# A change to a kernel

A Trainium2 kernel in raw Bass. Each change is traced through the code before it is run; then its result is given, and at the end why.

## The inputs

From the reference program:

~~~python
kernel_name = 'mk_xattn_ffn_d4_seqx_r8_16f22b'
~~~

The reference program's inputs, by name, type and shape:

~~~text
x: float32 [32, 128, 128]
ctx_1024: float32 [32, 128, 128]
mask_BxS2_ff1: float32 [32, 128]
mask_1x1xSxS2_bk0: bool [1, 1, 128, 128]
L0_xattn_Wq: float32 [128, 128]
L0_xattn_bq: float32 [128]
L0_xattn_Wk: float32 [128, 128]
L0_xattn_bk: float32 [128]
L0_xattn_Wv: float32 [128, 128]
L0_xattn_bv: float32 [128]
L0_xattn_Wo: float32 [128, 128]
L0_xattn_bo: float32 [128]
L0_ffn_gate_W: float32 [8, 128]
L0_ffn_expert_W: float32 [8, 128, 128]
L0_ffn_out_W: float32 [128, 128]
L1_xattn_wq: float32 [128, 128]
L1_xattn_wk: float32 [128, 128]
L1_xattn_wv: float32 [128, 128]
L1_xattn_ln_gamma: float32 [128]
L1_xattn_ln_beta: float32 [128]
L1_xattn_dense_w: float32 [128, 128]
L1_xattn_dense_b: float32 [128]
L1_ffn_Wg: float32 [8, 128]
L1_ffn_W1: float32 [8, 128, 512]
L1_ffn_b1: float32 [8, 512]
L1_ffn_W2: float32 [8, 512, 128]
L1_ffn_b2: float32 [8, 128]
L2_xattn_W_q: float32 [128, 128]
L2_xattn_b_q: float32 [128]
L2_xattn_W_k: float32 [128, 128]
L2_xattn_b_k: float32 [128]
L2_xattn_W_v: float32 [128, 128]
L2_xattn_b_v: float32 [128]
L2_xattn_W_o: float32 [128, 128]
L2_xattn_b_o: float32 [128]
L2_ffn_centroid: float32 [8, 128]
L2_ffn_Wg: float32 [8, 128, 342]
L2_ffn_bg: float32 [8, 342]
L2_ffn_W1: float32 [8, 128, 342]
L2_ffn_b1: float32 [8, 342]
L2_ffn_W2: float32 [8, 342, 128]
L2_ffn_b2: float32 [8, 128]
L3_xattn_Wq: float32 [1024, 128]
L3_xattn_bq: float32 [1024]
L3_xattn_Wk: float32 [1024, 128]
L3_xattn_bk: float32 [1024]
L3_xattn_Wv: float32 [1024, 128]
L3_xattn_bv: float32 [1024]
L3_xattn_Wo: float32 [128, 1024]
L3_xattn_bo: float32 [128]
L3_ffn_gate_w: float32 [8, 128]
L3_ffn_We: float32 [8, 128, 128]
~~~

## The kernel

This version passes the check below. Parts that the changes do not touch are left out, as marked.

~~~python
from contextlib import ExitStack
import concourse.bass as bass
from concourse import mybir
F32 = mybir.dt.float32
BF16 = mybir.dt.bfloat16
U8 = mybir.dt.uint8
I32 = mybir.dt.int32
ALU = mybir.AluOpType
ACT = mybir.ActivationFunctionType
AX = mybir.AxisListType
P = 128
B = 32
G = 4
NG = B // G
# ... lines 15 to 42 left out
def program(nc, t, out):
    ctx = ExitStack()
    with ctx:
# ... lines 46 to 696 left out
        def linear_attention(phase):
# ... lines 698 to 829 left out
                                              att[g % 2][:, j, :].rearrange("p (h e) -> p h e", h=H)[:, :, 4 * c + e],
                                              ident[:])
                        mm.then_inc(s["ring_ready"], 1)
                def regroup(g):
                    dst = ring_take(pe, ("attT", g))
                    for j in range(G):
                        for c in range(2):
                            ring_copied(pe, ("swap", g, j, c))
                        pe.nop(nofuse=True)
                        for k in range(DH):
                            mm = pe.transpose(dst[:, j * P + k * H:j * P + (k + 1) * H], swap[0:H, j, k, :],
                                              ident[0:H, 0:H])
                    mm.then_inc(s["ring_ready"], 1)
                def output(g):
                    dst = ring_take(pe, ("y", g))
                    pe.matmul(dst, ones[0:1, :], gb[0:1, 2, :].unsqueeze(1).broadcast_to([1, G, P]),
                              start=True, stop=False, skip_group_check=True)
                    ring_copied(pe, ("attT", g))
                    for j in range(G):
                        mm = pe.matmul(dst[:, j * P:(j + 1) * P], attT[:, j * P:(j + 1) * P], w[:, 3, :],
                                       start=False, stop=True, skip_group_check=True)
                    mm.then_inc(s["ring_ready"], 1)
                pe.wait_ge(s["masks_ready"], 1)
                for i in range(-2, NG + 1):
                    if 0 <= i + 1 < NG:
                        if i + 1 == 0:
                            pe.wait_ge(ww_in, 16 * LOADS)
                        project(i + 1)
                    if 0 <= i < NG:
                        turn_q(i)
                    if 0 <= i - 1 < NG:
                        lift(i - 1, 0)
                        lift(i - 1, 1)
                    if 0 <= i < NG:
                        keys_values(i)
                    if 0 <= i - 1 < NG:
                        lift(i - 1, 2)
                        lift(i - 1, 3)
                    if 0 <= i < NG:
                        attend(i)
                    if 0 <= i - 1 < NG:
                        regroup(i - 1)
                    if 0 <= i + 2 < NG:
                        turn(i + 2)
                    if 0 <= i - 1 < NG:
                        output(i - 1)
                barrier(pe, phase)
            def scalar(act):
                def keep_turn(g):
                    src = ring_read(act, ("turn", g))
                    if g >= 1:
                        act.wait_ge(s["proj_ready"], 3 * (g - 1) + 1)
                    act.activation(xnT, src, ACT.Copy).then_inc(emptied(("turn", g)), 1)
                def normed(g):
                    act.wait_ge(s["rs_ready"], g + 1)
                    for i, src in enumerate((Q, K, V)):
                        for j in range(G):
                            c = i * G + j
                            mm = act.activation(proj[g % 2][i][:, j, :], src[:, j * P:(j + 1) * P], ACT.Identity,
                                                bias=nm[g % 2][:, c:c + 1], scale=rs[g % 2][:, c:c + 1])
                        mm.then_inc(s["proj_free"], 1)
                def keep_q(g):
                    src = ring_read(act, ("q", g))
                    act.activation(qT[g % 2], src, ACT.Relu, bias=gcol[:, 1:2], scale=gcol[:, 0:1]
                                   ).then_inc(emptied(("q", g)), 1)
                def keep_swap(g, j, c):
                    src = ring_read(act, ("swap", g, j, c))
                    act.activation(swapped(j, c), src[0:H, :].rearrange("p (e n) -> p e n", e=4), ACT.Copy
                                   ).then_inc(emptied(("swap", g, j, c)), 1)
                def keep_attT(g):
                    src = ring_read(act, ("attT", g))
                    act.activation(attT.rearrange("p (j h k) -> p j k h", j=G, h=H),
                                   src.rearrange("p (j k h) -> p j k h", j=G, h=H), ACT.Copy
                                   ).then_inc(emptied(("attT", g)), 1)
                def normed_y(g):
                    act.wait_ge(s["yrs_ready"], g + 1)
                    src = ring_read(act, ("y", g))
                    for j in range(G):
                        mm = act.activation(y[g % 2][:, j, :], src[:, j * P:(j + 1) * P], ACT.Identity,
                                            bias=nmy[g % 2][:, j:j + 1], scale=rsy[g % 2][:, j:j + 1])
# ... lines 910 to 921 stand in the diff
                    if 0 <= i - 1 < NG:
                        keep_attT(i - 1)
                    if 0 <= i + 2 < NG:
                        keep_turn(i + 2)
                barrier(act, phase)
            def vector(dve):
                def normed(g):
                    if g >= 1:
                        ring_read(dve, ("turn", g - 1))
                    for j in range(G):
                        n = g * G + j
                        mm = dve.tensor_scalar(xn[:, j, :], x[:, n, :], mean[:, n:n + 1], rstd[:, n:n + 1],
                                               ALU.subtract, ALU.mult)
                    mm.then_inc(s["xn_ready"], 1)
                def moments(g):
                    for i, src in enumerate((Q, K, V)):
                        dve.wait_ge(s["proj_ready"], 3 * g + i + 1)
                        for j in range(G):
                            dve.bn_stats(bn[:, i * G + j, :], src[:, j * P:(j + 1) * P])
                    dve.drain()
                    for c in range(3 * G):
                        dve.bn_aggr(agg[g % 2][:, c, :], bn[:, c, :])
                    dve.drain()
                    dve.tensor_scalar(ve[g % 2], agg[g % 2][:, :, 1], EPS_1, None, ALU.add).then_inc(s["var_ready"], 1)
                def finish_k(g):
                    dve.wait_ge(s["kg_ready"], g + 1)
                    k = proj[g % 2][1]
                    dve.tensor_scalar(k, k, 0.0, EPS_K, ALU.max, ALU.add).then_inc(s["k_final"], 1)
                def finish_q(g):
                    ring_copied(dve, ("q", g))
                    dve.tensor_scalar(qT[g % 2], qT[g % 2], EPS_K, None, ALU.add).then_inc(s["qT_ready"], 1)
                def keep_swap(g, j, c):
                    src = ring_read(dve, ("swap", g, j, c))
                    dve.tensor_copy(swapped(j, c), src[0:H, :].rearrange("p (e n) -> p e n", e=4)
                                    ).then_inc(emptied(("swap", g, j, c)), 1)
                def mask_kv(g):
                    for c in range(2):
                        src = ring_read(dve, ("kv", g, c))
                        dve.tensor_tensor(kvx[g % 2][:, 2 * c:2 * c + 2, :],
                                          src[:, 0:2 * KW].rearrange("p (a k) -> p a k", a=2),
                                          block_mask.unsqueeze(1).broadcast_to([P, 2, KW]), ALU.mult
                                          ).then_inc(emptied(("kv", g, c)), 1)
                    dve.drain().then_inc(s["kv_masked"], 1)
                def normalise(g):
                    views = []
                    for c in range(2):
                        src = ring_read(dve, ("att", g, c))
                        views.append(src[:, 0:2 * KW].rearrange("p (a k) -> p a k", a=2))
                        dve.tensor_scalar(den[:, 2 * c:2 * c + 2, :], views[c][:, :, P:KW], EPS_K, None, ALU.add)
                    dve.drain()
                    dve.reciprocal(den, den)
                    dve.drain()
                    for c in range(2):
                        for a in range(2):
                            j = 2 * c + a
                            mm = dve.tensor_tensor(att[g % 2][:, j, :].rearrange("p (h e) -> p h e", h=H),
                                                   views[c][:, a, 0:P].rearrange("p (h e) -> p h e", h=H),
                                                   den[:, j, :].unsqueeze(2).broadcast_to([P, H, DH]), ALU.mult)
                        mm.then_inc(emptied(("att", g, c)), 1)
                    dve.drain().then_inc(s["att_normed"], 1)
                def moments_y(g):
                    src = ring_read(dve, ("y", g))
                    for j in range(G):
                        dve.bn_stats(bny[:, j, :], src[:, j * P:(j + 1) * P])
                    dve.drain()
                    for j in range(G):
                        dve.bn_aggr(aggy[g % 2][:, j, :], bny[:, j, :])
                    dve.drain()
                    dve.tensor_scalar(vey[g % 2], aggy[g % 2][:, :, 1], EPS_1, None, ALU.add
                                      ).then_inc(s["yvar_ready"], 1)
                def residual(g):
                    dve.wait_ge(s["yg_ready"], g + 1)
                    dve.wait_ge(s["xb_ready"], g + 1)
                    dve.tensor_tensor(x[:, g * G:(g + 1) * G, :], xb[g % 2], y[g % 2], ALU.add).then_inc(s["x_done"], 1)
                    dve.drain()
                    stats_of(dve, g * G, bnx, aggx).then_inc(s["stats_ready"], 1)
                normed(0)
                for i in range(-2, NG + 2):
                    if 0 <= i - 2 < NG:
                        moments_y(i - 2)
                    if 0 <= i + 1 < NG:
                        moments(i + 1)
                    if 0 <= i < NG:
                        finish_k(i)
                        finish_q(i)
                    if 0 <= i - 1 < NG:
                        keep_swap(i - 1, 1, 1)
                    if 0 <= i < NG:
                        mask_kv(i)
                    if 0 <= i - 1 < NG:
                        keep_swap(i - 1, 3, 1)
                    if 1 <= i + 2 < NG:
                        normed(i + 2)
                    if 0 <= i < NG:
                        normalise(i)
                    if 0 <= i - 2 < NG:
                        residual(i - 2)
                barrier(dve, phase)
            def gpsimd(pool):
                def scales(g):
                    pool.wait_ge(s["var_ready"], g + 1)
                    pool.tensor_tensor(rs[g % 2], ve[g % 2], half, ALU.pow)
                    pool.drain()
                    pool.tensor_tensor(nm[g % 2], agg[g % 2][:, :, 0], rs[g % 2], ALU.mult)
                    pool.drain()
                    pool.tensor_scalar(nm[g % 2], nm[g % 2], -1.0, None, ALU.mult).then_inc(s["rs_ready"], 1)
                def affine(g):
                    k, v = proj[g % 2][1:3]
                    em_g, em2_g = (e[:, g * G:(g + 1) * G] for e in (em, em2))
                    pool.wait_ge(s["proj_free"], 3 * g + 2)
                    pool.tensor_tensor(k, k, bc(gb[:, 0, :]), ALU.mult)
                    pool.drain()
                    pool.tensor_tensor(k, k, bc(gb[:, 1, :]), ALU.add).then_inc(s["kg_ready"], 1)
                    pool.wait_ge(s["proj_free"], 3 * g + 3)
                    pool.tensor_tensor(v, v, bc(gb[:, 0, :]), ALU.mult)
                    pool.drain()
                    pool.tensor_tensor(v, v, bc(gb[:, 1, :]), ALU.add)
                    if g >= 2:
                        pool.wait_ge(s["kv_masked"], g - 1)
                    pool.tensor_copy(v_wide[g % 2][:, :, P:KW], em_g.unsqueeze(2).broadcast_to([P, G, H]))
                    pool.drain()
                    pool.tensor_tensor(v_wide[g % 2][:, :, 0:P], v, em2_g.unsqueeze(2).broadcast_to([P, G, P]),
                                       ALU.mult).then_inc(s["v_ready"], 1)
                def scales_y(g):
                    pool.wait_ge(s["yvar_ready"], g + 1)
                    pool.tensor_tensor(rsy[g % 2], vey[g % 2], neg_half[:], ALU.pow)
                    pool.drain()
                    pool.tensor_tensor(nmy[g % 2], aggy[g % 2][:, :, 0], rsy[g % 2], ALU.mult)
                    pool.drain()
                    pool.tensor_scalar(nmy[g % 2], nmy[g % 2], -1.0, None, ALU.mult).then_inc(s["yrs_ready"], 1)
                def affine_y(g):
                    ring_copied(pool, ("y", g))
                    pool.tensor_tensor(y[g % 2], y[g % 2], bc(gb[:, 0, :]), ALU.mult).then_inc(s["yg_ready"], 1)
                def shifted(g):
                    if g >= 2:
                        pool.wait_ge(s["x_done"], g - 1)
                    pool.tensor_tensor(xb[g % 2], x[:, g * G:(g + 1) * G, :], bc(gb[:, 1, :]), ALU.add
                                       ).then_inc(s["xb_ready"], 1)
                pool.memset(half, -0.5)
                pool.memset(ones, 1.0)
                for view, n, wide in ((block_mask[:, 0:P], H, DH), (block_mask[:, P:KW], H, 1)):
                    pool.memset(view, 1.0)
                    pool.drain()
                    v3 = view.rearrange("p (h e) -> p h e", e=wide)
                    pool.affine_select(out=v3, in_=v3, compare_op=ALU.is_ge, fill=0.0, base=0,
                                       pattern=[[-DH, n], [0, wide]], channel_multiplier=1)
                    pool.drain()
                    pool.affine_select(out=v3, in_=v3, compare_op=ALU.is_ge, fill=0.0, base=DH - 1,
                                       pattern=[[DH, n], [0, wide]], channel_multiplier=-1)
                pool.drain().then_inc(s["masks_ready"], 1)
                pool.wait_ge(ww_in, 16 * LOADS)
                pool.tensor_tensor(em2, em, em, ALU.mult)
# ... lines 1074 to 1089 stand in the diff
        def expert_choice(phase):
            s = {n: sem(f"{n}_f1") for n in (
                "xn_ready", "tr_ready", "xnT_ready", "logits_ready", "shifted_ready", "exp_ready", "gates_ready",
                "gT_ready", "sel_ready", "selT_ready", "selT_copied", "pos_ready",
                "xg_ready", "oh_ready", "pg_ready", "ga_ready", "ga_evac", "pt_ready", "pt_evac", "h_ready",
                "h_evac", "w2_ready", "o2_evac", "y_ready", "x_done", "stats_ready")}
            K, F = 64, 512
            FB = F // P
            arena.restart()
            xn = [arena.take([G, P]) for _ in range(2)]
            xnT = [arena.take([W]) for _ in range(2)]
            lg = arena.take([B, E])
            gate_of = arena.take([B, E])
            top, total = arena.take([B]), arena.take([B])
            work = arena.take([2, P])
            best = arena.take([2, E])
            sel, selT = arena.take([2, P]), arena.take([2, P])
            slot = arena.take([B, E])
            iota = arena.take([K])
            upper = arena.take([P])
            onehot = [arena.take([E, K]) for _ in range(2)]
            weighted = [arena.take([E, K]) for _ in range(2)]
            weightedT = [arena.take([G, E // 2, P]) for _ in range(2)]
            exT = [arena.take([E, G * K]) for _ in range(2)]
            h1T = [arena.take([FB, G * K]) for _ in range(4)]
            out2 = arena.take([E // 2, G, P])
            b1c = arena.take([E, FB])
            b2p = arena.take([E // 2, P])
            bn, agg = arena.take([G, 6]), arena.take([G, 2])
            w1 = wide[:, 0:E * F].rearrange("p (e f) -> p e f", e=E)
            w2 = wide[:, E * F:2 * E * F].rearrange("p (e b m) -> p e b m", e=E, b=FB)
            def sync(sp):
                sp.dma_start(b1c, t["b1_1"]).then_inc(fw_in[1], 16)
                for e in range(E):
                    row = t["b2_1"][e].rearrange("(a n) -> a n", a=1)
                    sp.dma_start(b2p[K * (e % 2):K * (e % 2) + K, e // 2, :], row.broadcast_to([K, P])).then_inc(fw_in[1], 16)
                barrier(sp, phase)
            def tensor(pe):
                def turn(g, u):
                    pe.wait_ge(s["xn_ready"], g + 1)
                    for j in range(G):
                        mm = pe.transpose(bank[u][:, j * P:(j + 1) * P], xn[u][:, j, :], ident[:])
                    mm.then_inc(s["tr_ready"], 1)
                def prep(g, u, j, first=False):
                    pe.wait_ge(s["oh_ready"], G * g + j + 1)
                    if j == 0:
                        if not first:
                            pe.wait_ge(s["x_done"], g)
                    if not (first and j == 0):
                        pe.wait_ge(s["ga_evac"], G * g + j)
                    pe.matmul(bank[0][:], xn[u][:, j, :], onehot[j % 2].rearrange("p e k -> p (e k)"),
                              start=True, stop=True).then_inc(s["ga_ready"], 1)
                    pe.wait_ge(s["pg_ready"], G * g + j + 1)
                    if not (first and j == 0):
                        pe.wait_ge(s["pt_evac"], G * g + j)
                    for k in range(E // 2):
                        mm = pe.transpose(bank[1][:, k * P:(k + 1) * P],
                                          weighted[j % 2][:, 2 * k:2 * k + 2, :].rearrange("p e k -> p (e k)"), ident[:])
                    mm.then_inc(s["pt_ready"], 1)
                pe.wait_ge(fw_in[1], 16 * fw_loads[1])
                turn(0, 0)
                def logits(g, u, last):
                    if not last:
                        turn(g + 1, 1 - u)
                    pe.wait_ge(s["xnT_ready"], g + 1)
                    for j in range(G):
                        mm = pe.matmul(bank[2 + u][:, j * E:(j + 1) * E], xnT[u][:, j * P:(j + 1) * P], gates[1][:],
                                       start=True, stop=True)
                    mm.then_inc(s["logits_ready"], 1)
                loop(pe, logits)
                pe.wait_ge(s["gates_ready"], 1)
                for k in range(2):
                    mm = pe.transpose(bank[4][:, k * P:(k + 1) * P],
                                      gate_of[:, 16 * k:16 * k + 16, :].rearrange("p b e -> p (b e)"), ident[:])
                mm.then_inc(s["gT_ready"], 1)
                pe.wait_ge(s["sel_ready"], 1)
                for k in range(2):
                    mm = pe.transpose(bank[5][:, k * P:(k + 1) * P], sel[:, k, :], ident[:])
                mm.then_inc(s["selT_ready"], 1)
                pe.wait_ge(s["selT_copied"], 1)
# ... lines 1170 to 2021 left out
~~~

## The check

Each version is built for the chip and then run in the instruction-level simulator with its race detector on. The run must end, and the outputs must be finite and agree with the reference within bounds. A version can fail by a data race, a semaphore race, a deadlock, NaN or inf, wrong values, a read of memory that it has not written, or a refusal by the build. The simulator fills memory that was never written with NaN and refuses most reads of bytes that still belong to an earlier tile.

## Change 1, to the kernel above

~~~diff
--- before.py
+++ after.py
@@ -910,12 +910,15 @@
                     mm.then_inc(emptied(("y", g)), 1)
                 act.wait_ge(ww_in, 16 * LOADS)
                 for i in range(-2, NG + 2):
-                    if 0 <= i - 2 < NG:
-                        normed_y(i - 2)
                     if 0 <= i < NG:
                         keep_q(i)
                     if 0 <= i - 1 < NG:
-                        for j, c in ((0, 0), (0, 1), (1, 0), (2, 0), (2, 1), (3, 0)):
+                        for j, c in ((0, 0), (0, 1), (1, 0)):
+                            keep_swap(i - 1, j, c)
+                    if 0 <= i - 2 < NG:
+                        normed_y(i - 2)
+                    if 0 <= i - 1 < NG:
+                        for j, c in ((2, 0), (2, 1), (3, 0)):
                             keep_swap(i - 1, j, c)
                     if 0 <= i + 1 < NG:
                         normed(i + 1)
@@ -1074,16 +1077,17 @@
                 for i in range(-2, NG + 2):
                     if 0 <= i - 2 < NG:
                         scales_y(i - 2)
-                        affine_y(i - 2)
                     if 0 <= i + 1 < NG:
                         scales(i + 1)
-                    if 0 <= i < NG:
-                        shifted(i)
+                    if 0 <= i - 2 < NG:
+                        affine_y(i - 2)
                     if 0 <= i + 1 < NG:
                         affine(i + 1)
                     if 0 <= i - 2 < NG:
                         pool.wait_ge(s["stats_ready"], i - 1)
                         rstd_of(pool, (i - 2) * G)
+                    if 0 <= i < NG:
+                        shifted(i)
                 clear_twins(pool)
                 barrier(pool, phase)
             return sync, tensor, scalar, vector, gpsimd
~~~

### Trace

1. Diff, in order.
 - ACT loop: `normed_y(i - 2)` moves from the head of the iteration to after `keep_q(i)` and swaps (0,0), (0,1), (1,0) of group i-1. Swaps (2,0), (2,1), (3,0) follow it. Touched: y bank, `y[g % 2]`, `emptied`, `yrs_ready`.
 - Pool loop: `affine_y(i - 2)` moves behind `scales(i + 1)`, and `shifted(i)` moves to the end behind `rstd_of`. Touched: `y`, `xb`, `yg_ready`, `xb_ready`.

2. Ring order on PE, from the printed calls. One iteration takes q(i), swaps 00, 01, 10, 11 of i-1, kv(i,0), kv(i,1), swaps 20, 21, 30, 31, att(i,0), att(i,1), attT(i-1), turn(i+2), y(i-1). Let y(i-2) have index r. Next come q r+1, s00 r+2, s01 r+3, s10 r+4, s11 r+5.

3. Can ACT wait for s10 while PE waits for y(i-2) to be emptied? The ring's length is in left-out lines. PSUM has 8 banks, and Q, K, V each hold 512 fp32 columns, one bank each, leaving room for at most 5. With 5, s10 reuses r-1, which is turn(i+1). ACT emptied that at the end of its iteration i-1. Only s11 reuses y's bank, and DVE reads s11, so ACT does not need it before `normed_y`. With 4 banks s10 would need y emptied and this would hang; the printed lines do not fix the length.

4. Middle trip, i=3, on 5 banks. q(3) needs att(2,0) and s00 needs att(2,1), both emptied by DVE `normalise(2)` in trip 2. s01 needs attT(1), emptied by ACT in trip 2. ACT reaches `normed_y(1)`, waiting `yrs_ready` >= 2. Pool `scales_y(1)` comes first in pool trip 3 and waits for `moments_y(1)`, first in DVE trip 3. DVE's preceding `residual(0)` waits `yg_ready` >= 1 from pool trip 2. That chain advances.

5. Does pool's new order make a cycle? `scales(4)` waits `var_ready` 5 from `moments(4)`. That needs `project(4)`, the head of PE trip 3, whose K, Q, V banks ACT `normed(3)` read in trip 2. It needs nothing from `affine_y(1)`. Then `affine_y(1)` waits y(1) copied, which step 4 reaches. `affine(4)` waits `proj_free` 14 and 15 from ACT `normed(4)`, after s30. s30 needs s11 emptied by DVE (`keep_swap(i - 1, 1, 1)`), preceded by `finish_k(3)`, whose `kg_ready` 4 came from pool trip 2. No backward edge.

6. `shifted(i)` last: pool trip 3 first waits `stats_ready` >= 2, from `residual(1)`. That waits `xb_ready` >= 2, given by `shifted(1)` at the end of pool trip 1, and `yg_ready` >= 2 from `affine_y(1)`, earlier in pool trip 3. First case: `residual(0)` in trip 2 needs `shifted(0)`, done at the end of trip 0. Last: `shifted(7)` runs in trip 7 and is consumed in trip 9. All groups are still covered.

7. Overwrites. `xb[g % 2]` is guarded by `pool.wait_ge(s["x_done"], g - 1)`. `x` of group g is read by `shifted(g)` before `residual(g)` writes it, by `xb_ready`. `y[1]` written by `normed_y(3)`: `yrs_ready` 4 follows `moments_y(3)` on DVE, after `residual(1)` and its `dve.drain()`. `nmy[1]` rewritten by `scales_y(3)` follows `affine_y(1)`'s `ring_copied(pool, ("y", g))`. These edges survive the move.

8. Same-engine pool hazards: `affine_y` touches only `y` and `gb`; neither is written by the adjacent `scales`. `em2` reaches `affine(0)` past the drains in `scales(0)`. `shifted` after `rstd_of` uses `xb`, `x`, `gb`, not `rstd`. At trips 8 and 9 `shifted` is absent, so the tail before `clear_twins` is as before.

9. Could `emptied` counts be upset? Formerly ACT emptied its entries in ring order; now q, s00, s01, s10 precede the older y. If `emptied` named one semaphore per bank, these five lie in five banks, and each bank's order holds. If it named one per engine counted in ring order, the wait for y could be met by q's increment. The helper is left out; its argument is a ring key and not an engine, which fits a bank lookup, and nothing printed shows the other.

10. Trips 8 and 9: y(7) is taken on PE in trip 8. ACT trip 9 has no q and no swaps, so `normed_y(7)` runs at once. Trip 8: q(8) is absent and s00..s10 of group 7 sit at r+1..r+3, inside the ring. First y, trip 2: the same layout as step 2.

11. Weighing: no printed edge breaks. The riskiest new access is `affine_y` reading `y` with y's bank released after three swaps; `ring_copied(pool, ("y", g))` orders it, and five ring banks leave s10 free of y. The residual risk is a shorter ring (hang) or per-engine counting in the unseen helpers. A pass is forecast.

Verdict before the run: it passes the check (chance of passing: 77 in 100).

### Result

The version passed the check. It also gave the right result on a Trainium2 chip.

## Why change 1 passed

A near version deadlocked:

~~~text
DeadlockException: Deadlock detected!
simulate(): machine quiescent with 16 timeline(s) still parked — deadlock:
  Core 0: PL waits for DVE, DVE waits for PL.
  The program has branches, so an instruction said to be still to come may never run.
  Core 0: PL is stuck at I-21837 (TensorTensor, kernel.py:1061): x_done_1 (Sem175) is 0 and must be >= 1. DVE I-17116 (TensorTensor, kernel.py:998) would add 1, but comes 1 instruction after I-17115, where DVE is stuck; 7 more instructions would add to it.
[cut]
~~~

From that version to this one:

~~~diff
--- before.py
+++ after.py
@@ -1080,6 +1080,4 @@
                     if 0 <= i + 1 < NG:
                         scales(i + 1)
-                    if 0 <= i < NG:
-                        shifted(i)
                     if 0 <= i - 2 < NG:
                         affine_y(i - 2)
@@ -1089,4 +1087,6 @@
                         pool.wait_ge(s["stats_ready"], i - 1)
                         rstd_of(pool, (i - 2) * G)
+                    if 0 <= i < NG:
+                        shifted(i)
                 clear_twins(pool)
                 barrier(pool, phase)
~~~

The place most easily broken is the pool wait inside `shifted(g)`: `pool.wait_ge(s["x_done"], g - 1)` for g >= 2. Only DVE `residual` raises `x_done`, after `dve.wait_ge(s["yg_ready"], g + 1)`, and only pool `affine_y` raises `yg_ready`. By the code, then, in trip i `affine_y(i - 2)` must stand before `shifted(i)` on pool.

The near version puts `shifted(i)` first. In trip 2, `shifted(2)` wants `x_done` >= 1. `residual(0)` would give it, but needs `yg_ready` >= 1 from `affine_y(0)`, which stands behind `shifted(2)`. The message matches: PL stuck with `x_done_1` 0 and needing 1, DVE stuck one instruction before I-17116, which would add it. The message does not name DVE's semaphore. `yg_ready` is likely, since `shifted(0)` already raised `xb_ready` in trip 0.

This version runs `affine_y(i - 2)`, then `pool.wait_ge(s["stats_ready"], i - 1)`, and last `shifted(i)`. `stats_ready` is raised at the end of `residual(i - 2)`, after its `x_done`, so from trip 2 on `x_done` is already i - 1 when `shifted(i)` waits. The late `shifted(i)` starves nothing, as `residual(i)` reads `xb` two trips later. The old order also had `affine_y(i - 2)` ahead of `shifted(i)`.

The trace in hindsight. The forecast was right. Steps 5 and 6 decided it: they followed `yg_ready`, `xb_ready` and `stats_ready` through trip 3 and found no backward edge. The wait that breaks the near version, `x_done` in `shifted`, was quoted in step 7 only as an overwrite guard and never run as a possible block; step 6 holds the facts that close it. Steps 3, 4, 9 and 10 rested on the left-out ring helpers: five ring banks and counting per bank were assumed. The pass rules out the hang of step 3, and so a ring of four banks, and a caught miscount of step 9, but does not show which semaphore scheme is used.

To carry over. When blocks are reordered on one engine's queue, run every wait inside the moved block back to its incrementing instruction, and check that nothing this chain needs now stands behind the moved block on the same queue.
